# A change to a kernel

A Trainium2 kernel in raw Bass. Each change is traced through the code before it is run; then its result is given, and at the end why.

## The inputs

From the reference program:

~~~python
kernel_name = 'mk_adj_resnorm_d1_adj_r2_c26ffe'
_drawn_inputs = setup_inputs
def setup_inputs(seed: int=0):
    np.random.seed(seed)
    _w = jnp.asarray
    def _rec_inputs():
        import jax
        import jax.numpy as jnp
        _gk = jax.random.key(seed)
        x = 7.22e-05 + 1 * jax.random.normal(jax.random.fold_in(_gk, 1), (128, 64, 512), jnp.float32)
        _a = jax.random.bernoulli(jax.random.fold_in(_gk, 2), 0.125, (128, 64, 64))
        _a = jnp.logical_or(_a, jnp.eye(64, dtype=bool))
        adj = _a.astype(jnp.int32)
        return (x, adj)
    x, adj = _rec_inputs()
    def _L0_gnn_setup():
        import jax, jax.numpy as jnp
        import numpy as np
        import math
        D_MODEL = 512
        N_HEADS = 16
        D_HEAD = D_MODEL // N_HEADS
        B, S = (4, 1024)
        key = jax.random.key(seed)
        ks = jax.random.split(key, 10)
        x = jax.random.normal(ks[0], (B, S, D_MODEL), dtype=jnp.float32)
        mask = jax.random.randint(ks[1], (B, S, S), 0, 2, dtype=jnp.int32)
        eye = jnp.eye(S, dtype=jnp.int32)[None]
        mask = jnp.maximum(mask, eye)
        std = 1.0 / math.sqrt(D_MODEL)
        Wq = jax.random.normal(ks[2], (D_MODEL, D_MODEL), dtype=jnp.float32) * std
        Wk = jax.random.normal(ks[3], (D_MODEL, D_MODEL), dtype=jnp.float32) * std
        Wv = jax.random.normal(ks[4], (D_MODEL, D_MODEL), dtype=jnp.float32) * std
        Wo = jax.random.normal(ks[5], (D_MODEL, D_MODEL), dtype=jnp.float32) * std
        bq = jnp.zeros((D_MODEL,), dtype=jnp.float32)
        bk = jnp.zeros((D_MODEL,), dtype=jnp.float32)
        bv = jnp.zeros((D_MODEL,), dtype=jnp.float32)
        bo = jnp.zeros((D_MODEL,), dtype=jnp.float32)
        return {'x': x, 'mask': mask, 'Wq': Wq, 'bq': bq, 'Wk': Wk, 'bk': bk, 'Wv': Wv, 'bv': bv, 'Wo': Wo, 'bo': bo}
    _L0_gnn_all = _L0_gnn_setup()
    _L0_gnn_in = {k: v for k, v in _L0_gnn_all.items() if k in ('Wq', 'bq', 'Wk', 'bk', 'Wv', 'bv', 'Wo', 'bo')}
    del _L0_gnn_all
    return {'x': x, 'adj': adj, 'L0_gnn_Wq': _L0_gnn_in['Wq'], 'L0_gnn_bq': _L0_gnn_in['bq'], 'L0_gnn_Wk': _L0_gnn_in['Wk'], 'L0_gnn_bk': _L0_gnn_in['bk'], 'L0_gnn_Wv': _L0_gnn_in['Wv'], 'L0_gnn_bv': _L0_gnn_in['bv'], 'L0_gnn_Wo': _L0_gnn_in['Wo'], 'L0_gnn_bo': _L0_gnn_in['bo']}
def setup_inputs(seed=0):
    import zlib
    import numpy as np
    out = dict(_drawn_inputs(seed))
    spreads = {'L0_gnn_bq': (0.0, 0.1),
     'L0_gnn_bk': (0.0, 0.1),
     'L0_gnn_bv': (0.0, 0.1),
     'L0_gnn_bo': (0.0, 0.1)}
    factors = {}
    for name, (base, spread) in spreads.items():
        noise = np.random.default_rng([zlib.crc32(name.encode()), seed]).standard_normal(out[name].shape)
        drawn = base * np.exp(spread * noise) if base else spread * noise
        out[name] = jnp.asarray(drawn.astype(out[name].dtype))
    for name, factor in factors.items():
        out[name] = (out[name] * factor).astype(out[name].dtype)
    return out
~~~

## The kernel

This version passes the check below. Parts that the changes do not touch are left out, as marked.

~~~python
from contextlib import ExitStack
import concourse.bass as bass
from concourse import mybir
F32 = mybir.dt.float32
F32R = mybir.dt.float32r
I32 = mybir.dt.int32
ALU = mybir.AluOpType
ACT = mybir.ActivationFunctionType
AX_X = mybir.AxisListType.X
P = 128
GRAPHS, NODES, D = 128, 64, 512
HEADS = 16
DH = D // HEADS
KC = D // P
HC = P // DH
SQ = 32
TILES = GRAPHS * NODES // P
GT = 4
GROUPS = TILES // GT
SCALE = float(DH) ** -0.5
EPS = 1e-5
MASKED = -3.0e38
DMA = 16
LOOP = 2 * GT
# ... lines 25 to 31 stand in the diff
def attention_kernel(nc, xt_dram, x_dram, adj_dram, w_dram, b_dram, out_dram):
    ctx = ExitStack()
    with ctx:
        def sb(name, shape, dt=F32):
            return ctx.enter_context(nc.sbuf_tensor(name, shape, dt))
        def sem(name):
            return ctx.enter_context(nc.semaphore(name))
        w_hi = [sb(f"w{n}_hi", [P, KC, D], F32R) for n in "qkvo"]
        w_lo = [sb(f"w{n}_lo", [P, KC, D], F32R) for n in "qkvo"]
        x_raw = sb("x_raw", [P, 2, KC, D])
        x_hi = sb("x_hi", [P, 2, KC, D], F32R)
        x_lo = sb("x_lo", [P, 2, KC, D], F32R)
        qt = sb("qt", [P, 2, KC, D])
        kt = sb("kt", [P, 2, KC, D])
        kt_diag = sb("kt_diag", [P, KC, 2, HC, NODES])
# ... lines 47 to 56 stand in the diff
        bv = sb("bv", [P, D])
        bo = sb("bo", [P, D])
        top = sb("top", [P, 2, HEADS])
        total = sb("total", [P, 2, HEADS])
        inverse = sb("inverse", [P, 2, HEADS])
        stats = sb("stats", [P, 2, 6])
        moments = sb("moments", [P, 2, 2])
        shifted = sb("shifted", [P, 2, 1])
        rstd = sb("rstd", [P, 2, 1])
# ... lines 66 to 84 stand in the diff
        w_lo_done = sem("w_lo_done")
        const_done, warm_done = sem("const_done"), sem("warm_done")
        x_hi_done = sem("x_hi_done")
        x_lo_done = sem("x_lo_done")
        q_proj, k_proj = sem("q_proj"), sem("k_proj")
        q_done, k_done = sem("q_done"), sem("k_done")
        bias_done = sem("bias_done")
        v_proj, v_done = sem("v_proj"), sem("v_done")
        first_spread = sem("first_spread")
        spread_done = sem("spread_done")
        zeroed = sem("zeroed")
        scored = sem("scored")
        masked = sem("masked")
        topped = sem("topped")
# ... lines 99 to 103 left out
        squares_done = sem("squares_done")
        pt_done = sem("pt_done")
        mixed = sem("mixed")
        ot_hi_done = sem("ot_hi_done")
        ot_lo_done = sem("ot_lo_done")
        y_proj = sem("y_proj")
        row_biased = sem("row_biased")
        row_added = sem("row_added")
        row_stats = sem("row_stats")
        row_moments = sem("row_moments")
        row_shifted = sem("row_shifted")
        row_rstd = sem("row_rstd")
        row_done = sem("row_done")
        pe_went_on, dve_went_on, pool_went_on = sem("pe_went_on"), sem("dve_went_on"), sem("pool_went_on")
        w_raw = [qt[:, 1], kt[:, 1], row[:, :, :], soft[:, :, :].rearrange("p a (c n) -> p (a c) n", n=D)]
        def by_head(ap):
            return ap.rearrange("p (h k) -> p h k", k=NODES)
        def run_slots(eng, slot, peeled):
            for c in range(GT):
                slot(0, c)
# ... lines 124 to 130 stand in the diff
            ops.tensor_tensor(by_head(soft[:, c % 2, :]), by_head(soft[:, c % 2, :]),
                              inverse[:, c % 2, :].unsqueeze(2).to_broadcast([P, HEADS, NODES]),
                              ALU.mult).then_inc(normed, 1)
        def spread(copy, c, r, chunks):
            f, t = slice(r * DH, (r + 1) * DH), c % GT
            return copy(kt_diag[f, chunks, :, r, :],
                        kt[f, c // GT % 2, chunks, t * P:(t + 1) * P].rearrange("p c (g k) -> p c g k", g=2))
        block = ctx.enter_context(nc.Block())
        @block.sync
        def _(sp):
            def load_x(i, c):
# ... lines 142 to 149 stand in the diff
                sp.dma_start(row[:, c % 4], x_dram[8 * i + c]).then_inc(row_in[c % 4], DMA)
            for kc in range(KC):
                sp.dma_start(w_raw[0][:, kc, :], w_dram[0][:, kc, :]).then_inc(wq_in[kc], DMA)
                sp.dma_start(x_raw[:, 0, kc, :], xt_dram[0, :, kc, :]).then_inc(x0_in[kc], DMA)
            for kc in range(KC):
                sp.dma_start(w_raw[1][:, kc, :], w_dram[1][:, kc, :]).then_inc(wk_in[kc], DMA)
            for dst, src in zip((bq, bk, bv, bo), b_dram):
                sp.dma_start(dst[:, :], src).then_inc(b_in, DMA)
            sp.dma_start(w_raw[2], w_dram[2]).then_inc(w_in[2], DMA)
            load_adj(0, 0)
            load_x(0, GT)
            sp.dma_start(w_raw[3], w_dram[3]).then_inc(w_in[3], DMA)
            sp.wait_ge(x_hi_done, KC)
            sp.wait_ge(x_lo_done, KC)
# ... lines 164 to 184 stand in the diff
        @block.tensor
        def _(pe):
            def split_matmul(out, kc, left_hi, left_lo, right_hi, right_lo):
                nc.tensor.matmul(out, left_hi, right_hi, start=kc == 0, stop=False)
                nc.tensor.matmul(out, left_hi, right_lo, start=False, stop=False)
                return nc.tensor.matmul(out, left_lo, right_hi, start=False, stop=kc == KC - 1)
            def project_v(i, c, kc):
# ... lines 192 to 201 stand in the diff
                    last.then_inc(v_proj, 1)
            def project_q_chunk(i, c, kc, bank):
                buf, m = c // GT % 2, slice(c % GT * P, (c % GT + 1) * P)
# ... lines 205 to 214 stand in the diff
                if c != 3:
                    wait_for(pe, k_done, J)
                if c % GT == 0 and c > 0:
                    pe.wait_ge(x_hi_done, J + GT)
                    pe.wait_ge(x_lo_done, J + GT)
                for kc in range(KC):
                    if c == 0:
                        pe.wait_ge(w_hi_done, KC + kc + 1)
                        pe.wait_ge(w_lo_done, KC + kc + 1)
# ... lines 224 to 238 stand in the diff
            def score(i, c, kc):
                T, buf, t = 8 * i + c, c // GT % 2, c % GT
                if t == 0 and c < LAST:
                    pe.wait_ge(q_done, T + kc + 1)
                elif t % 2 == 0 and c >= LAST:
                    pe.wait_ge(q_done, LAST + t + kc // 2 + 1)
                if c == 0:
                    pe.wait_ge(first_spread, kc + 1)
                elif kc == 0:
                    pe.wait_ge(spread_done, T)
                if kc == 0:
                    wait_for(pe, masked, T - 1)
                for graph in range(2):
                    rows = slice(t * P + graph * NODES, t * P + (graph + 1) * NODES)
                    last = nc.tensor.matmul(
                        psum_s[graph * NODES:(graph + 1) * NODES, c % 2, kc // 2,
                               kc % 2 * HC * NODES:(kc % 2 + 1) * HC * NODES],
                        qt[:, buf, kc, rows], kt_diag[:, kc, graph, :, :].rearrange("p h k -> p (h k)"),
                        start=True, stop=True)
                if kc == KC - 1:
                    last.then_inc(scored, 1)
            def mix(i, c):
# ... lines 261 to 290 stand in the diff
                for kc in range(KC):
                    nc.tensor.matmul(y_bank(c), ot_hi[:, kc, :], w_hi[3][:, kc, :], start=kc == 0, stop=False)
                    nc.tensor.matmul(y_bank(c), ot_hi[:, kc, :], w_lo[3][:, kc, :], start=False, stop=False)
                pe.wait_ge(ot_lo_done, T + 1)
                for kc in range(KC):
                    last = nc.tensor.matmul(y_bank(c), ot_lo[:, kc, :], w_hi[3][:, kc, :],
                                            start=False, stop=kc == KC - 1)
                last.then_inc(y_proj, 1)
            def slot(i, c):
                if c < TILES:
                    score(i, c, 0)
                    score(i, c, 1)
                    score(i, c, 2)
# ... lines 304 to 338 stand in the diff
                pe.wait_ge(w_hi_done, kc + 1)
# ... lines 340 to 347 stand in the diff
                if project == "q":
                    project_q(0, c)
# ... lines 350 to 356 stand in the diff
            def split_x(i, c):
                buf, t = c // GT % 2, c % GT
                if t == 0:
                    act.wait_ge(x_in[buf], DMA * (i + c // GT // 2 + (1 if buf else 0)))
                    if c >= 2 * GT:
                        act.wait_ge(q_proj, 8 * i + c - GT)
                if c >= 2 * GT:
# ... lines 364 to 370 stand in the diff
                    act.wait_ge(scored, J - m - GT)
                nc.scalar.activation(qt[:, buf, m, :], bank, ACT.Identity,
                                     bias=bq[:, m:m + 1], scale=1.0).then_inc(q_done, 1)
            def read_k(i, c, bank=psum_k[:, :]):
                J, buf, m = 8 * i + c, c // GT % 2, c % GT
                act.wait_ge(k_proj, J + 1)
                if c >= 2 * GT:
# ... lines 378 to 391 stand in the diff
                T = 8 * i + c
                act.wait_ge(centred, T + 1)
                nc.scalar.activation(soft[:, c % 2, :], soft[:, c % 2, :], ACT.Exp,
                                     scale=SCALE).then_inc(exped, 1)
            def spread_k(i, c):
                T = 8 * i + c
                act.wait_ge(scored, T)
                if c >= LAST:
                    if c % 2 == 0:
                        act.wait_ge(k_done, LAST + c % GT + 2)
                elif c % GT == 0:
                    act.wait_ge(k_done, T + GT)
                for r in range(HC):
                    last = spread(nc.scalar.copy, c, r, slice(0, KC))
                last.then_inc(spread_done, 1)
            def read_ot(i, c):
# ... lines 408 to 435 stand in the diff
                elif n == 1:
                    act.wait_ge(wk_in[kc], DMA)
                elif kc == 0:
                    act.wait_ge(w_in[n], DMA)
                nc.scalar.copy(w_hi[n][:, kc, :], w_raw[n][:, kc, :]).then_inc(w_hi_done, 1)
            for kc in range(KC):
                split_w(0, kc)
                act.wait_ge(x0_in[kc], DMA)
                nc.scalar.copy(x_hi[:, 0, kc, :], x_raw[:, 0, kc, :]).then_inc(x_hi_done, 1)
            for kc in range(KC):
# ... lines 446 to 459 stand in the diff
                    elif n < 4:
                        split_x(0, GT + part)
                    else:
                        split_w(3, part)
            run_slots(act, slot, 3)
        @block.vector
        def _(dve):
            def split_x(i, c):
                buf, rows = c // GT % 2, slice(c % GT * P, (c % GT + 1) * P)
                dve.wait_ge(x_hi_done, 8 * i + c + 1)
                nc.vector.tensor_tensor(x_lo[:, buf, :, rows], x_raw[:, buf, :, rows],
                                        x_hi[:, buf, :, rows].bitcast(F32), ALU.subtract).then_inc(x_lo_done, 1)
            def read_v(i, c):
                T = 8 * i + c
                dve.wait_ge(v_proj, T + 1)
                wait_for(dve, mixed, T - 1)
                nc.vector.tensor_tensor(v[:, c % 2, :], psum_v[:, :], bv[:, :], ALU.add).then_inc(v_done, 1)
            def mask(i, c):
                T = 8 * i + c
                if c % GT == 0:
                    dve.wait_ge(bias_done, 2 * i + c // GT + 1)
                dve.wait_ge(scored, T + 1)
                wait_for(dve, pt_done, T - 1)
                nc.vector.tensor_tensor(
                    by_head(soft[:, c % 2, :]),
                    psum_s[:, c % 2].rearrange("p b (h k) -> p (b h) k", k=NODES),
                    bias[:, c // GT % 2, c % GT, :].unsqueeze(1).to_broadcast([P, HEADS, NODES]),
                    ALU.add).then_inc(masked, 1)
                dve.wait_ge(masked, T + 1)
                nc.vector.tensor_reduce(top[:, c % 2, :], by_head(soft[:, c % 2, :]), AX_X,
                                        ALU.max).then_inc(topped, 1)
            def transpose(i, c):
# ... lines 492 to 506 stand in the diff
                T = 8 * i + c
                dve.wait_ge(exped, T + 1)
                nc.vector.tensor_reduce(total[:, c % 2, :], by_head(soft[:, c % 2, :]), AX_X,
                                        ALU.add).then_inc(summed, 1)
                dve.wait_ge(summed, T + 1)
                nc.vector.reciprocal(inverse[:, c % 2, :], total[:, c % 2, :]).then_inc(inverted, 1)
            def split_ot(i, c):
# ... lines 514 to 524 stand in the diff
                dve.wait_ge(row_biased, T + 1)
                nc.vector.tensor_tensor(row[:, c % 4, :], y_bank(c), row[:, c % 4, :],
                                        ALU.add).then_inc(row_added, 1)
                dve.wait_ge(row_added, T + 1)
                nc.vector.bn_stats(stats[:, c % 2, :], row[:, c % 4, :]).then_inc(row_stats, 1)
                dve.wait_ge(row_stats, T + 1)
                dve.sem_inc(dve_went_on, 1)
                nc.vector.bn_aggr(moments[:, c % 2, :], stats[:, c % 2, :]).then_inc(row_moments, 1)
            def norm_row(i, c):
                T = 8 * i + c
                dve.wait_ge(row_rstd, T + 1)
# ... lines 536 to 568 stand in the diff
                                        w_hi[n][:, kc, :].bitcast(F32), ALU.subtract).then_inc(w_lo_done, 1)
            nc.vector.memset(w_hi[3][:, 0, :].bitcast(F32), 0.0).then_inc(warm_done, 1)
            for kc in range(KC):
                split_w(0, kc)
                dve.wait_ge(x_hi_done, kc + 1)
                nc.vector.tensor_tensor(x_lo[:, 0, kc, :], x_raw[:, 0, kc, :],
                                        x_hi[:, 0, kc, :].bitcast(F32), ALU.subtract).then_inc(x_lo_done, 1)
            def spread_first(kc):
                dve.wait_ge(k_done, kc + 1)
                for r in range(HC):
                    last = spread(nc.vector.tensor_copy, 0, r, slice(kc, kc + 1))
                last.then_inc(first_spread, 1)
            for kc in range(KC):
                split_w(1, kc)
            dve.wait_ge(zeroed, 1)
            spread_first(0)
            for kc in range(KC):
                split_w(2, kc)
            spread_first(1)
            dve.wait_ge(b_in, DMA * 4)
            for c in range(GT, 2 * GT):
                split_x(0, c)
            for half in range(2):
                spread_first(2 + half)
                split_w(3, 2 * half)
                split_w(3, 2 * half + 1)
            dve.wait_ge(w_lo_done, 4 * KC)
# ... lines 596 to 608 stand in the diff
                pool.wait_ge(row_in[c % 4], DMA * (2 * i + c // 4 + 1))
                nc.gpsimd.tensor_tensor(row[:, c % 4, :], row[:, c % 4, :], bo[:, :],
                                        ALU.add).then_inc(row_biased, 1)
            def centre(i, c):
                pool.wait_ge(topped, 8 * i + c + 1)
                nc.gpsimd.tensor_tensor(by_head(soft[:, c % 2, :]), by_head(soft[:, c % 2, :]),
                                        top[:, c % 2, :].unsqueeze(2).to_broadcast([P, HEADS, NODES]),
                                        ALU.subtract).then_inc(centred, 1)
            def make_rstd(i, c):
                T = 8 * i + c
                pool.wait_ge(row_moments, T + 1)
                nc.gpsimd.tensor_tensor(shifted[:, c % 2, :], moments[:, c % 2, 1:2], eps[:, :],
                                        ALU.add).then_inc(row_shifted, 1)
                pool.wait_ge(row_shifted, T + 1)
                nc.gpsimd.tensor_tensor(rstd[:, c % 2, :], shifted[:, c % 2, :], minus_half[:, :],
                                        ALU.pow).then_inc(row_rstd, 1)
# ... lines 625 to 645 stand in the diff
    import concourse.bacc as bacc
    from concourse.bass_utils import run_bass_kernel_spmd
    x, adj = np.asarray(x), np.asarray(adj)
    rows = x.reshape(TILES, P, D)
    arrays = {
        "xt": np.ascontiguousarray(x.reshape(GROUPS, GT * P, KC, P).transpose(0, 3, 2, 1)),
        "x": np.ascontiguousarray(rows),
        "adj": np.ascontiguousarray(adj.reshape(GROUPS, GT, P, NODES).transpose(0, 2, 1, 3)),
    }
    for name, w in zip("qkvo", (L0_gnn_Wq, L0_gnn_Wk, L0_gnn_Wv, L0_gnn_Wo)):
        arrays["w" + name] = np.ascontiguousarray(np.asarray(w).reshape(KC, P, D).transpose(1, 0, 2))
    for name, b in zip("qkvo", (L0_gnn_bq, L0_gnn_bk, L0_gnn_bv, L0_gnn_bo)):
        b = np.asarray(b)
        arrays["b" + name] = np.ascontiguousarray(b.reshape(KC, P).T if name in "qk" else b.reshape(1, D))
# ... lines 660 to 663 left out
    out = nc.dram_tensor("out_rows", (TILES, P, D), F32, kind="ExternalOutput").ap()
    by_feature = [dram[f"in_b{n}"] for n in "qk"]
    on_all_rows = [dram[f"in_b{n}"].to_broadcast([P, D]) for n in "vo"]
# ... lines 667 to 669 left out
    return result.results[0]["out_rows"].reshape(GRAPHS, NODES, D)
~~~

## The check

Each version is built for the chip and then run in the instruction-level simulator with its race detector on. The run must end, and the outputs must be finite and agree with the reference within bounds. A version can fail by a data race, a semaphore race, a deadlock, NaN or inf, wrong values, a read of memory that it has not written, or a refusal by the build. The simulator fills memory that was never written with NaN and refuses most reads of bytes that still belong to an earlier tile.

## Change 1, to the kernel above

~~~diff
--- before.py
+++ after.py
@@ -25,7 +25,7 @@
 START = [("k", 0), ("q", 2), ("k", 1), ("q", 3), ("k", 2), ("k", 3)]
 LAST = TILES - GT
 UNITS = {LAST - 4: (0, 1), LAST - 3: (2,), LAST - 2: (3,), LAST - 1: (4, 5), LAST: (6,), LAST + 1: (7,)}
-WARM_START, WARM_PT, WARM_OT, WARM_LAST_PT = 9, 20, 7, 6
+WARM_START, WARM_LAST_PT = 9, 8
 def wait_for(eng, sem, count):
     if not isinstance(count, int) or count > 0:
         eng.wait_ge(sem, count)
@@ -47,10 +47,10 @@
         v = sb("v", [P, 2, D])
         row = sb("row", [P, 4, D])
         soft = sb("soft", [P, 2, HEADS * NODES])
-        pt = sb("pt", [P, HEADS, NODES])
+        pt = sb("pt", [P, HEADS, P])
         ot_hi = sb("ot_hi", [P, KC, P], F32R)
         ot_lo = sb("ot_lo", [P, KC, P], F32R)
-        adj = sb("adj", [P, 2, GT, NODES], I32)
+        adj = sb("adj", [P, GT, NODES], I32)
         bias = sb("bias", [P, 2, GT, NODES])
         bq = sb("bq", [P, KC])
         bk = sb("bk", [P, KC])
@@ -66,19 +66,19 @@
         eps = sb("eps", [P, 1])
         minus_half = sb("minus_half", [P, 1])
         psum_s = ctx.enter_context(nc.psum_tensor("psum_s", [P, 2, 2, D], F32))
-        psum_o = ctx.enter_context(nc.psum_tensor("psum_o", [P, 2, D], F32))
+        psum_ot = ctx.enter_context(nc.psum_tensor("psum_ot", [P, D], F32))
+        psum_y = ctx.enter_context(nc.psum_tensor("psum_y", [P, D], F32))
         psum_v = ctx.enter_context(nc.psum_tensor("psum_v", [P, D], F32))
         psum_k = ctx.enter_context(nc.psum_tensor("psum_k", [P, D], F32))
-        psum_y, psum_q = psum_o[:, 0], psum_o[:, 1]
         def y_bank(c):
-            return {TILES - 2: psum_v[:, :], TILES - 1: psum_k[:, :]}.get(c, psum_y)
+            return {TILES - 2: psum_k, TILES - 1: psum_v}.get(c, psum_y)[:, :]
         wq_in = [sem(f"wq_in{n}") for n in range(KC)]
         wk_in = [sem(f"wk_in{n}") for n in range(KC)]
         x0_in = [sem(f"x0_in{n}") for n in range(KC)]
         w_in = {2: sem("wv_in"), 3: sem("wo_in")}
         b_in = sem("b_in")
         x_in = [sem("x_in0"), sem("x_in1")]
-        adj_in = [sem("adj_in0"), sem("adj_in1")]
+        adj_in = sem("adj_in")
         row_in = [sem(f"row_in{n}") for n in range(4)]
         stored = [sem(f"stored{n}") for n in range(4)]
         w_hi_done = sem("w_hi_done")
@@ -124,7 +124,7 @@
             with eng.Fori(0, (GROUPS - 1 - peeled) // 2) as i:
                 for c in range(GT, GT + LOOP):
                     slot(i, c)
-            for c in range(TILES - peeled * GT, TILES + 2):
+            for c in range(TILES - peeled * GT, TILES + 3):
                 slot(0, c)
         def norm(eng, ops, i, c):
             eng.wait_ge(inverted, 8 * i + c + 1)
@@ -142,8 +142,7 @@
                 g, buf = 2 * i + c // GT, c // GT % 2
                 sp.dma_start(x_raw[:, buf], xt_dram[g]).then_inc(x_in[buf], DMA)
             def load_adj(i, c):
-                g, buf = 2 * i + c // GT, c // GT % 2
-                sp.dma_start(adj[:, buf], adj_dram[g]).then_inc(adj_in[buf], DMA)
+                sp.dma_start(adj[:, :, :], adj_dram[2 * i + c // GT]).then_inc(adj_in, DMA)
             def load_row(i, c):
                 if c >= 4:
                     sp.wait_ge(stored[c % 4], DMA * (2 * i + c // 4))
@@ -164,21 +163,20 @@
             load_x(0, 2 * GT)
             sp.wait_ge(w_hi_done, 3 * KC)
             sp.wait_ge(w_lo_done, 3 * KC)
-            load_row(0, 0)
             def slot(i, c):
                 T = 8 * i + c
                 if c % GT == 0 and c < TILES - GT:
-                    wait_for(sp, bias_done, 2 * i + c // GT)
+                    sp.wait_ge(bias_done, 2 * i + c // GT + 1)
                     load_adj(i, c + GT)
                 if c % GT == 0 and c < TILES - 3 * GT:
                     sp.wait_ge(x_hi_done, T + 2 * GT)
                     sp.wait_ge(x_lo_done, T + 2 * GT)
                     load_x(i, c + 3 * GT)
-                if c < TILES - 1:
-                    load_row(i, c + 1)
-                if c >= 2:
-                    sp.wait_ge(row_done, T - 1)
-                    sp.dma_start(out_dram[T - 2], row[:, (c - 2) % 4]).then_inc(stored[(c - 2) % 4], DMA)
+                if c < TILES:
+                    load_row(i, c)
+                if c >= 3:
+                    sp.wait_ge(row_done, T - 2)
+                    sp.dma_start(out_dram[T - 3], row[:, (c - 3) % 4]).then_inc(stored[(c - 3) % 4], DMA)
             run_slots(sp, slot, 3)
             for n in range(4):
                 sp.wait_ge(stored[n], DMA * TILES // 4)
@@ -192,10 +190,14 @@
                 T, buf, at = 8 * i + c, c // GT % 2, slice(c % GT * P, (c % GT + 1) * P)
                 if kc == 0:
                     if c == 0:
-                        pe.wait_ge(k_done, KC)
                         pe.wait_ge(w_hi_done, 3 * KC)
                         pe.wait_ge(w_lo_done, 3 * KC)
-                    wait_for(pe, v_done, T)
+                    if c <= LAST - GT:
+                        pe.wait_ge(q_done, T + GT)
+                    elif len(UNITS.get(c - 1, ())) > 1:
+                        pe.wait_ge(q_done, LAST + UNITS[c - 1][1] // 2 + 1)
+                    else:
+                        pe.wait_ge(v_done, T)
                 last = split_matmul(psum_v[:, :], kc, x_hi[:, buf, kc, at], x_lo[:, buf, kc, at],
                                     w_hi[2][:, kc, :], w_lo[2][:, kc, :])
                 if kc == KC - 1:
@@ -205,10 +207,12 @@
                 return split_matmul(bank, kc, w_hi[0][:, kc, m], w_lo[0][:, kc, m],
                                     x_hi[:, buf, kc, :], x_lo[:, buf, kc, :])
             def project_q(i, c):
-                if c < 2 * GT:
+                if c < GT:
                     pe.wait_ge(q_done, c)
+                else:
+                    pe.wait_ge(v_done, 8 * i + c - GT + 1)
                 for kc in range(KC):
-                    last = project_q_chunk(i, c, kc, psum_q)
+                    last = project_q_chunk(i, c, kc, psum_v[:, :])
                 last.then_inc(q_proj, 1)
             def project_k(i, c, bank=psum_k[:, :]):
                 J, buf, m = 8 * i + c, c // GT % 2, slice(c % GT * P, (c % GT + 1) * P)
@@ -224,15 +228,14 @@
                     last = split_matmul(bank, kc, w_hi[1][:, kc, m], w_lo[1][:, kc, m],
                                         x_hi[:, buf, kc, :], x_lo[:, buf, kc, :])
                 last.then_inc(k_proj, 1)
-            def project_unit(n):
+            def project_unit(n, bank):
                 buf, half, w, proj = LAST // GT % 2, n // 4 * 2 * P, 1 - n % 2, (k_proj, q_proj)[n % 2]
                 if n == 0:
                     pe.wait_ge(x_hi_done, TILES)
                     pe.wait_ge(x_lo_done, TILES)
-                pe.wait_ge((q_done, k_done)[n % 2], LAST + (n + 1) // 2)
                 for m in (n // 2 % 2 * 2, n // 2 % 2 * 2 + 1):
                     for kc in range(KC):
-                        last = split_matmul(psum_k[:, m % 2 * 2 * P:(m % 2 + 1) * 2 * P], kc,
+                        last = split_matmul(bank[:, m % 2 * 2 * P:(m % 2 + 1) * 2 * P], kc,
                                             w_hi[w][:, kc, m * P:(m + 1) * P], w_lo[w][:, kc, m * P:(m + 1) * P],
                                             x_hi[:, buf, kc, half:half + 2 * P], x_lo[:, buf, kc, half:half + 2 * P])
                 last.then_inc(proj, 1)
@@ -261,30 +264,22 @@
                 T = 8 * i + c
                 pe.wait_ge(pt_done, T + 1)
                 pe.wait_ge(v_done, T + 1)
-                if c < TILES - 1:
-                    wait_for(pe, row_added, T)
-                if c == 0:
-                    pe.wait_ge(q_done, GT + 2)
-                elif c < LAST - GT:
-                    pe.wait_ge(q_done, T + GT + 1)
                 pe.sem_inc(pe_went_on, 1)
-                for kc in range(KC):
-                    for r in range(HC):
-                        h = kc * HC + r
-                        for graph in range(2):
-                            keys = slice(graph * NODES, (graph + 1) * NODES)
-                            last = nc.tensor.matmul(
-                                psum_o[r * DH:(r + 1) * DH, graph, kc * NODES:(kc + 1) * NODES],
-                                v[keys, c % 2, h * DH:(h + 1) * DH], pt[keys, h, :],
-                                start=True, stop=True)
+                for h in range(HEADS):
+                    r, kc = h % HC, h // HC
+                    last = nc.tensor.matmul(psum_ot[r * DH:(r + 1) * DH, kc * P:(kc + 1) * P],
+                                            v[:, c % 2, h * DH:(h + 1) * DH], pt[:, h, :],
+                                            start=True, stop=True)
                 last.then_inc(mixed, 1)
             def project_out(i, c):
                 T = 8 * i + c
                 pe.wait_ge(ot_hi_done, T + 1)
-                if c < TILES - 2:
-                    pe.wait_ge(ot_lo_done, T + 1)
-                elif c == TILES - 2:
+                if c == TILES - 2:
+                    pe.wait_ge(q_done, TILES)
+                elif c == TILES - 1:
                     pe.wait_ge(v_done, TILES)
+                else:
+                    wait_for(pe, row_added, T)
                 if c == 0:
                     pe.wait_ge(w_hi_done, 4 * KC)
                     pe.wait_ge(w_lo_done, 4 * KC)
@@ -304,35 +299,27 @@
                     project_v(i, c, 0)
                     project_v(i, c, 1)
                     score(i, c, 3)
-                if c == 1:
-                    project_q(0, 1 + GT)
-                elif 2 <= c <= TILES and c != TILES - 1:
-                    if c == TILES:
-                        keep_warm(WARM_LAST_PT)
-                    mix(i, c - 1)
-                if c < TILES:
                     project_v(i, c, 2)
                     project_v(i, c, 3)
-                if c == 1:
-                    mix(0, 0)
-                elif c == TILES - 1:
-                    pe.wait_ge(q_done, TILES)
-                    keep_warm(WARM_PT)
-                    mix(0, c - 1)
-                    keep_warm(WARM_OT)
+                if 2 <= c <= TILES + 1:
+                    project_out(i, c - 2)
                 if c < LAST - GT:
                     project_k(i, c + GT)
-                elif len(UNITS.get(c, ())) > 1:
-                    project_unit(UNITS[c][0])
-                if 1 <= c <= TILES:
-                    project_out(i, c - 1)
-                if c < LAST - GT and c != 1:
                     project_q(i, c + GT)
                 elif c in UNITS:
-                    project_unit(UNITS[c][-1])
+                    n = UNITS[c][0]
+                    pe.wait_ge((q_done, k_done)[n % 2], LAST + (n + 1) // 2)
+                    project_unit(n, psum_k)
+                    if len(UNITS[c]) > 1:
+                        pe.wait_ge(v_done, c + 1)
+                        project_unit(UNITS[c][1], psum_v)
+                if c == TILES:
+                    keep_warm(WARM_LAST_PT)
+                if 1 <= c <= TILES:
+                    mix(i, c - 1)
             def keep_warm(count):
                 for _ in range(count):
-                    nc.tensor.matmul(psum_k[:, :], w_hi[3][:, 0, 0:P], w_hi[3][:, 0, :], start=True, stop=True)
+                    nc.tensor.matmul(psum_v[:, :], w_hi[3][:, 0, 0:P], w_hi[3][:, 0, :], start=True, stop=True)
             pe.wait_ge(warm_done, 1)
             keep_warm(WARM_START)
             for kc in range(KC):
@@ -340,8 +327,8 @@
                 pe.wait_ge(w_lo_done, kc + 1)
                 pe.wait_ge(x_hi_done, kc + 1)
                 pe.wait_ge(x_lo_done, kc + 1)
-                first = project_q_chunk(0, 0, kc, psum_q)
-                second = project_q_chunk(0, 1, kc, psum_y)
+                first = project_q_chunk(0, 0, kc, psum_v[:, :])
+                second = project_q_chunk(0, 1, kc, psum_ot[:, :])
             first.then_inc(q_proj, 1)
             second.then_inc(q_proj, 1)
             for project, c in START:
@@ -350,7 +337,7 @@
                 elif c < 3:
                     project_k(0, c)
                 else:
-                    project_k(0, c, psum_v[:, :])
+                    project_k(0, c, psum_ot[:, :])
             run_slots(pe, slot, 3)
         @block.scalar
         def _(act):
@@ -364,7 +351,7 @@
                     act.wait_ge(v_proj, 8 * i + c - 2 * GT + 1)
                 rows = slice(t * P, (t + 1) * P)
                 nc.scalar.copy(x_hi[:, buf, :, rows], x_raw[:, buf, :, rows]).then_inc(x_hi_done, 1)
-            def read_q(i, c, bank=psum_q):
+            def read_q(i, c, bank=psum_v[:, :]):
                 J, buf, m = 8 * i + c, c // GT % 2, c % GT
                 act.wait_ge(q_proj, J + 1)
                 if c >= 2 * GT:
@@ -378,14 +365,14 @@
                     act.wait_ge(scored, J - m - GT)
                 nc.scalar.activation(kt[:, buf, m, :], bank, ACT.Identity,
                                      bias=bk[:, m:m + 1], scale=1.0).then_inc(k_done, 1)
-            def read_unit(n):
+            def read_unit(n, bank):
                 buf, half = LAST // GT % 2, n // 4 * 2 * P
                 to, b, proj, done = ((kt, bk, k_proj, k_done), (qt, bq, q_proj, q_done))[n % 2]
                 act.wait_ge(proj, LAST + n // 2 + 1)
                 act.wait_ge(scored, LAST - GT)
                 for m in (n // 2 % 2 * 2, n // 2 % 2 * 2 + 1):
                     last = nc.scalar.activation(
-                        to[:, buf, m, half:half + 2 * P], psum_k[:, m % 2 * 2 * P:(m % 2 + 1) * 2 * P],
+                        to[:, buf, m, half:half + 2 * P], bank[:, m % 2 * 2 * P:(m % 2 + 1) * 2 * P],
                         ACT.Identity, bias=b[:, m:m + 1], scale=1.0)
                 last.then_inc(done, 1)
             def exp(i, c):
@@ -408,28 +395,24 @@
                 T = 8 * i + c
                 act.wait_ge(mixed, T + 1)
                 wait_for(act, y_proj, T)
-                nc.scalar.copy(ot_hi[:, :, :].rearrange("p c (b q) -> p b c q", b=2),
-                               psum_o[:, :, 0:KC * NODES].rearrange("p b (c q) -> p b c q", q=NODES)
-                               ).then_inc(ot_hi_done, 1)
+                nc.scalar.copy(ot_hi[:, :, :].rearrange("p c q -> p (c q)"), psum_ot[:, :]).then_inc(ot_hi_done, 1)
             def slot(i, c):
-                if c == 1:
-                    read_q(0, 1 + GT)
-                if c == TILES - 1:
-                    exp(0, c)
-                if 1 <= c <= TILES:
-                    read_ot(i, c - 1)
                 if c < TILES - 2 * GT:
                     split_x(i, c + 2 * GT)
-                if c < TILES - 1:
+                if c < TILES:
                     exp(i, c)
                 if c < LAST - GT:
                     read_k(i, c + GT)
+                elif c in UNITS:
+                    read_unit(UNITS[c][0], psum_k)
                 if c < TILES - 1:
                     spread_k(i, c + 1)
-                if c < LAST - GT and c != 1:
+                if c < LAST - GT:
                     read_q(i, c + GT)
-                for n in UNITS.get(c, ()):
-                    read_unit(n)
+                elif len(UNITS.get(c, ())) > 1:
+                    read_unit(UNITS[c][1], psum_v)
+                if 1 <= c <= TILES:
+                    read_ot(i, c - 1)
             def split_w(n, kc):
                 if n == 0:
                     act.wait_ge(wq_in[kc], DMA)
@@ -446,14 +429,14 @@
                 split_w(1, kc)
             act.wait_ge(b_in, DMA * 4)
             read_q(0, 0)
-            read_q(0, 1, psum_y)
+            read_q(0, 1, psum_ot[:, :])
             for n, (project, c) in enumerate(START):
                 if project == "q":
                     read_q(0, c)
                 elif c < 3:
                     read_k(0, c)
                 else:
-                    read_k(0, c, psum_v[:, :])
+                    read_k(0, c, psum_ot[:, :])
                 for part in (n % 2 * 2, n % 2 * 2 + 1):
                     if n < 2:
                         split_w(2, part)
@@ -492,15 +475,16 @@
                 T = 8 * i + c
                 dve.wait_ge(normed, T + 1)
                 wait_for(dve, mixed, T)
-                nc.vector.transpose(pt[:, :, :].rearrange("p h q -> p (h q)"),
-                                    soft[:, c % 2, :]).then_inc(squares_done, 1)
+                for graph in range(2):
+                    own = slice(graph * NODES, (graph + 1) * NODES)
+                    last = nc.vector.transpose(pt[own, :, own], by_head(soft[own, c % 2, :]))
+                last.then_inc(squares_done, 1)
                 dve.wait_ge(squares_done, T + 1)
                 for q0 in range(0, P, SQ):
                     half = q0 // SQ % 2
                     k0 = q0 + SQ * (1 - 2 * half)
                     keys = slice((1 - half) * SQ, (2 - half) * SQ)
-                    queries = slice(half * SQ, (half + 1) * SQ)
-                    last = nc.vector.transpose(pt[k0:k0 + SQ, :, queries],
+                    last = nc.vector.transpose(pt[k0:k0 + SQ, :, q0:q0 + SQ],
                                                by_head(soft[q0:q0 + SQ, c % 2, :])[:, :, keys])
                 last.then_inc(pt_done, 1)
             def sum_up(i, c):
@@ -514,11 +498,9 @@
                 T = 8 * i + c
                 dve.wait_ge(ot_hi_done, T + 1)
                 wait_for(dve, y_proj, T)
-                nc.vector.tensor_tensor(
-                    ot_lo[:, :, :].rearrange("p c (b q) -> p b c q", b=2),
-                    psum_o[:, :, 0:KC * NODES].rearrange("p b (c q) -> p b c q", q=NODES),
-                    ot_hi[:, :, :].rearrange("p c (b q) -> p b c q", b=2).bitcast(F32),
-                    ALU.subtract).then_inc(ot_lo_done, 1)
+                nc.vector.tensor_tensor(ot_lo[:, :, :].rearrange("p c q -> p (c q)"), psum_ot[:, :],
+                                        ot_hi[:, :, :].rearrange("p c q -> p (c q)").bitcast(F32),
+                                        ALU.subtract).then_inc(ot_lo_done, 1)
             def add_row(i, c):
                 T = 8 * i + c
                 dve.wait_ge(y_proj, T + 1)
@@ -536,33 +518,23 @@
                 nc.vector.tensor_scalar(row[:, c % 4, :], row[:, c % 4, :], moments[:, c % 2, 0:1],
                                         rstd[:, c % 2, :], ALU.subtract, ALU.mult).then_inc(row_done, 1)
             def slot(i, c):
+                if c < TILES:
+                    mask(i, c)
+                    read_v(i, c)
+                if 1 <= c < TILES:
+                    transpose(i, c - 1)
+                if c < TILES:
+                    sum_up(i, c)
                 if c == TILES - 1:
-                    mask(0, c)
-                    transpose(0, c - 1)
-                    sum_up(0, c)
                     norm(dve, nc.vector, 0, c)
-                    read_v(0, c)
                     split_ot(0, c - 1)
                     transpose(0, c)
-                    norm_row(0, c - 2)
-                    add_row(0, c - 1)
-                    return
-                if c < TILES:
-                    mask(i, c)
-                if 1 <= c <= TILES:
+                if c >= 3:
+                    norm_row(i, c - 3)
+                if 2 <= c <= TILES + 1:
+                    add_row(i, c - 2)
+                if 1 <= c <= TILES and c != TILES - 1:
                     split_ot(i, c - 1)
-                if c < TILES:
-                    read_v(i, c)
-                if c >= 2:
-                    norm_row(i, c - 2)
-                if c < TILES - 2 * GT:
-                    split_x(i, c + 2 * GT)
-                if c < TILES:
-                    sum_up(i, c)
-                if 1 <= c <= TILES:
-                    add_row(i, c - 1)
-                if c < TILES - 2:
-                    transpose(i, c)
             def split_w(n, kc):
                 dve.wait_ge(w_hi_done, n * KC + kc + 1)
                 nc.vector.tensor_tensor(w_lo[n][:, kc, :], w_raw[n][:, kc, :],
@@ -596,13 +568,20 @@
             run_slots(dve, slot, 3)
         @block.gpsimd
         def _(pool):
+            def split_x(i, c):
+                buf, rows = c // GT % 2, slice(c % GT * P, (c % GT + 1) * P)
+                if c == 2 * GT:
+                    pool.wait_ge(x_lo_done, c)
+                pool.wait_ge(x_hi_done, 8 * i + c + 1)
+                nc.gpsimd.tensor_tensor(x_lo[:, buf, :, rows], x_raw[:, buf, :, rows],
+                                        x_hi[:, buf, :, rows].bitcast(F32), ALU.subtract).then_inc(x_lo_done, 1)
             def make_bias(i, c):
                 g, buf = 2 * i + c // GT, c // GT % 2
-                pool.wait_ge(adj_in[buf], DMA * (i + c // GT // 2 + 1))
+                pool.wait_ge(adj_in, DMA * (g + 1))
                 if c >= 2 * GT:
                     pool.wait_ge(masked, 4 * g - GT)
                 pool.sem_inc(pool_went_on, 1)
-                nc.gpsimd.tensor_scalar(bias[:, buf], adj[:, buf], 0.0, MASKED, ALU.is_equal,
+                nc.gpsimd.tensor_scalar(bias[:, buf], adj[:, :, :], 0.0, MASKED, ALU.is_equal,
                                         ALU.mult).then_inc(bias_done, 1)
             def add_bo(i, c):
                 T = 8 * i + c
@@ -625,21 +604,24 @@
             def slot(i, c):
                 if c < TILES:
                     centre(i, c)
+                if c < TILES - 2 * GT:
+                    split_x(i, c + 2 * GT)
                 if c % GT == 1 and c < TILES - GT:
                     make_bias(i, c + GT)
                 if c < TILES - 1:
                     norm(pool, nc.gpsimd, i, c)
-                if 1 <= c <= TILES:
-                    make_rstd(i, c - 1)
+                if 2 <= c <= TILES + 1:
+                    make_rstd(i, c - 2)
                 if c < TILES:
                     add_bo(i, c)
+            nc.gpsimd.memset(pt[:, :, :], 0.0)
             nc.gpsimd.memset(kt_diag[:, :, :, :, :], 0.0).then_inc(zeroed, 1)
             nc.gpsimd.memset(eps[:, :], EPS)
             nc.gpsimd.memset(minus_half[:, :], -0.5).then_inc(const_done, 1)
             pool.wait_ge(const_done, 1)
             make_bias(0, 0)
             pool.wait_ge(b_in, DMA * 4)
-            run_slots(pool, slot, 1)
+            run_slots(pool, slot, 3)
 _SHAPES = {"xt": (GROUPS, P, KC, D), "x": (TILES, P, D), "adj": (GROUPS, P, GT, NODES)}
 def kernel(x, adj, L0_gnn_Wq, L0_gnn_bq, L0_gnn_Wk, L0_gnn_bk, L0_gnn_Wv, L0_gnn_bv, L0_gnn_Wo, L0_gnn_bo):
     import numpy as np
~~~

### Trace

1. Hunks in order.
   - Warm constants are cut to two.
   - `pt` widens to [P,HEADS,P]. `adj` loses its double buffer.
   - `psum_o` splits into `psum_ot` and `psum_y`. `y_bank` gives tile 62 `psum_k` and tile 63 `psum_v`. `adj_in` becomes one semaphore.
   - The epilogue runs to `TILES + 3`.
   - SP: adj loads wait for one more bias, row loads move to slot c, stores to T-3.
   - PE: Q and V share `psum_v`, units take a bank, `mix` uses K=128, `project_out` moves to c-2, slots are reordered.
   - ACT: banks and order; `read_ot` becomes a plain copy.
   - DVE: block-diagonal transposes, `split_ot`, new slot order.
   - Pool: takes `split_x`, makes rstd for c-2, clears `pt`, peels 3.

2. Space. PSUM: `psum_s` 4 banks, plus ot, y, v and k, is 8 of 8. SBUF: `pt` +4096 bytes and `adj` -1024. The printed buffers come to about 196,000 bytes per partition, against the roughly 208 KiB that the Trainium skill's SBUF page calls usable. Space closes.

3. Does the transpose put the right data in `pt`? For graph 1, `own` = 64:128. The streamed input [64,16,64] and output [64,16,64] both have 64 columns per head, a multiple of 32, so each 32x32 block is transposed in its place. The on-diagonal blocks are right and the others wrong. The four later transposes then write `pt[k0:k0 + SQ, :, q0:q0 + SQ]`: q0=64 gives half 0, k0=96, keys 32:64, columns 64:96. That is key 32..63 of graph 1 against query 64..95, as wanted. q0=96 gives k0=64, keys 0:32. Every own-graph block is overwritten properly, after `dve.wait_ge(squares_done, T + 1)`.

4. Who writes the cross-graph quarters, which `mix` now reads? `nc.gpsimd.memset(pt[:, :, :], 0.0)` does, with no increment. The next Pool instruction increments `zeroed`. Each Q7 core serves its own partitions in program order, and completion needs all eight, so the `kt_diag` completion covers the `pt` memset. DVE waits `zeroed` before its first spread, far before the first transpose, and PE reaches `pt` through `pt_done`. No later write touches these quarters, so the zeros last.

5. `mix` values: h=5 gives r=1, kc=1, output partitions 32:64, columns 128:256, stationary `v[:, c % 2, 160:192]`, moving `pt[:, 5, :]`. The feature index 160 = 1*128+32 agrees with ot chunk 1. Output is [32,128], inside one bank, and each region is one complete matmul, so the `first_mm` clearing of bits loses nothing.

6. Is `psum_ot` free when `mix(T)` writes? It waits `pt_done >= T+1`. `transpose(T)` stands in DVE slot T+1, after `split_ot(T-1)` at the end of slot T. For T=63 the special branch runs `split_ot(62)` before `transpose(63)`. `split_ot` itself waits `ot_hi_done`, hence ACT's read. For T=0 the prior use is K chunk 3: `score(0,0,3)` waits `first_spread` 4, which follows `k_done` 4. Earlier, that K chunk follows q chunk 3, which waited `q_done >= 3`, so chunk 1 had been read from the bank. Ordered.

7. `psum_v`, first trip: q0 is computed there, q2 waits `q_done` 2, q3 waits 3, `project_v(0)` waits 4, `project_q(4)` waits `v_done` 1. The removed `k_done` wait guarded a K chunk no longer in this bank. Middle, T=20: V waits `q_done` 24 and Q 24 waits `v_done` 21. Tail: V 56 waits 60; unit 1 waits `v_done` 57; V 57 waits 60+0+1=61, which unit 1 supplies; V 58 and 59 wait `v_done`; unit 5 waits `v_done` 60; V 60 waits 60+2+1=63, supplied by unit 5. Closes on both sides.

8. `psum_k` at the tail: unit 0 waits `q_done` 60, and ACT reads K 59 before Q 59. Unit 2 waits `q_done` 61, after ACT read unit 0 and then 1. Units 3, 4, 6, 7 wait 62, 62, 63, 64 on the matching counter. `spread_k(60)` needs `k_done` 62 in ACT slot 59: units 0 and 2 were read in slots 56 and 57. `spread_k(62)` needs 64 in slot 61: unit 6 was read in slot 60. Score 62 needs `q_done` 64: slot 61. `project_out(62)` waits `q_done` 64.

9. Could `keep_warm(8)` in slot 64 overwrite `psum_v` before `read_v(63)`? The PE has just run `project_out(62)`, whose `pe.wait_ge(ot_lo_done, T + 1)` asks 63. `split_ot(62)` follows `read_v(63)` on DVE. Ordered. Then `project_out(63)` restarts the bank from the same engine.

10. Deadlock over one slot c. PE needs `q_done` c+4, `ot_lo_done` c-1, `row_added` c-2 from slot c-1, then `v_done` c+1 from DVE's early `read_v(c)`, which asks only `mixed` c-1. `mix(c-1)` asks `pt_done` c, needing `normed` c from Pool slot c-1. ACT's x split asks `v_proj` c+1, issued by PE without anything from ACT slot c. Pool's split then follows ACT's first act. DVE `add_row(c-2)` asks `y_proj` c-1, issued by PE before K. DVE's `norm_row(c-3)` needs Pool slot c-1. DVE's `split_ot(c-1)` is last and needs ACT's `read_ot`, which follows `mix(c-1)`. No cycle; slots 63 to 66 give each of tiles 60 to 63 its one `norm_row` and one store.

11. `x_lo_done` now has two incrementers. DVE supplies 4+4=8; Pool's first call has `c == 2 * GT` and waits 8 before it increments. No count can be met by a mixture. Pool's overwrite of `x_lo` is behind `x_hi_done`, and ACT split only after `q_proj` and `v_proj` passed. Peel 3 makes Pool's loop stop at T=51, so the bounds c<56 are static; the total is still 64.

12. Single `adj`: SP at slot 0 waits `bias_done` 1, then loads group 1; Pool slot 1 waits `adj_in` 32. Slot 4 waits `bias_done` 2. Never two loads in flight, so one semaphore suffices.

13. Rows: load c waits store c-4, issued in SP slot c-1. `ot_hi` rewrite waits `y_proj` T, which includes the PE's `ot_lo_done` wait, so DVE's read is over. `moments` slot T%2 is rewritten in slot T+4, after `norm_row(T)` in T+3. `rstd` follows that through `row_moments`.

14. Operand legality: Pool's split and memset touch SBUF only; the fp32r output on Pool is new, and the Trainium skill does not say it is barred. The DVE `split_ot` has one PSUM input. The [64,16,64] transpose keeps multiples of 32.

15. Weighing: nothing found races, stalls or reads unwritten bytes. The riskiest access is `mix` reading the off-diagonal of `pt`, closed by the memset ahead of `zeroed`. Residual doubt lies in the Pool fp32r write and the strided transpose. The forecast is a pass.

Verdict before the run: it passes the check (chance of passing: 86 in 100).

### Result

The version passed the check.

## Why change 1 passed

A near version deadlocked:

~~~text
DeadlockException: Deadlock detected!
simulate(): machine quiescent with 11 timeline(s) still parked — deadlock:
  The program has branches, so an instruction said to be still to come may never run.
  Core 0: PL is stuck at I-4095 (TensorTensor, kernel.py:576): x_hi_done (Sem130) is 64 and must be >= 65. Everything found on this core that adds to it has run; ACT I-2881 (TensorCopy, kernel.py:353) is the last in program order.
  Core 0: DVE is stuck at I-3674 (EventSemaphore, just before kernel.py:480): normed (Sem149) is 56 and must be >= 57. PL I-4011 (TensorTensor, kernel.py:131) adds 1 on each pass of its loop, and PL is stuck in that loop at I-4095; 11 more instructions would add to it.
[cut]
~~~

From that version to this one:

~~~diff
--- before.py
+++ after.py
@@ -622,5 +622,5 @@
             make_bias(0, 0)
             pool.wait_ge(b_in, DMA * 4)
-            run_slots(pool, slot, 1)
+            run_slots(pool, slot, 3)
 _SHAPES = {"xt": (GROUPS, P, KC, D), "x": (TILES, P, D), "adj": (GROUPS, P, GT, NODES)}
 def kernel(x, adj, L0_gnn_Wq, L0_gnn_bq, L0_gnn_Wk, L0_gnn_bk, L0_gnn_Wv, L0_gnn_bv, L0_gnn_Wo, L0_gnn_bo):
~~~

The riskiest place is the moved x split. Pool's `slot` now runs `split_x(i, c + 2 * GT)` under `if c < TILES - 2 * GT:`. Inside `eng.Fori` the Python `c` is only 4 to 11, so that test is always true there, whatever tile `8 * i + c` is. The code's rule: a guard on `c` limits the tile only in the peeled slots, where `i` is 0. The loop must therefore end before tile 56.

With `GROUPS` 16, `run_slots(pool, slot, 3)` gives (16-1-3)//2 = 6 trips, ending at tile 8*5+11 = 51. Slots 52 onward are unrolled; the last split, at 55, handles tile 63 and waits `x_hi_done` 64.

The near version's `run_slots(pool, slot, 1)` gives 7 trips. At i=6, c=8 (tile 56) Pool calls `split_x(6, 16)`, which waits 8*6+16+1 = 65. ACT makes only 64, exactly the message: "x_hi_done (Sem130) is 64 and must be >= 65". Pool had normalised tiles 0 to 55, so DVE waits for `normed` 57 at 56.

In the old kernel the split stood in DVE's `slot` under `run_slots(dve, slot, 3)`; Pool had no split and could peel one group. This version on a chip: not run.

The trace in hindsight. The forecast was right. Step 11 decided it: "Peel 3 makes Pool's loop stop at T=51" is correct, and it ties the bound to the moved split, though without working out that one peeled group would demand 65.

Step 10 is false where it says `read_v(c)` "asks only `mixed` c-1": it also has `dve.wait_ge(v_proj, T + 1)`, that is c+1, and it stands behind `mask`'s waits. PE issues V before needing that `v_done`, so the conclusion stands.

Step 15 left the Pool fp32r write and the strided transpose open; the pass shows the build and simulator accept both, with values in bounds, and settles nothing on a chip.

To carry over. When work with a guard on the slot index moves to another engine's `slot`, recount that engine's `run_slots` peel: the loop's last tile, 8*i+c, must stay inside the guard's bound.
